# A change to a kernel

A Trainium2 kernel in Tile for eight cores. Each change is traced through the code before it is run; then its result is given, and at the end why.

## The inputs

From the reference program:

~~~python
kernel_name = 'mk_audio_tower_d1_tok_audfeat1024_r4_acee5c'
~~~

The reference program's inputs, by name, type and shape, before any split over the cores:

~~~text
x: bfloat16 [128, 125, 256]
L0_tok_Wv: bfloat16 [256, 256]
L0_tok_bv: bfloat16 [256]
L0_tok_Wo: bfloat16 [256, 256]
L0_tok_bo: bfloat16 [256]
L0_tok_decay_w: bfloat16 [32]
L0_attn_log_dt: bfloat16 [256]
L0_attn_log_A_real: bfloat16 [256, 32]
L0_attn_A_imag: bfloat16 [256, 32]
L0_attn_C: bfloat16 [256, 32, 2]
L0_attn_D: bfloat16 [256]
L0_ffn_rW1: bfloat16 [256, 1024]
L0_ffn_rb1: bfloat16 [1024]
L0_ffn_rW2: bfloat16 [1024, 1024]
L0_ffn_rb2: bfloat16 [1024]
L0_ffn_rW3: bfloat16 [1024, 8]
L0_ffn_rb3: bfloat16 [8]
L0_ffn_eW1: bfloat16 [8, 256, 1024]
L0_ffn_eb1: bfloat16 [8, 1024]
L0_ffn_eW2: bfloat16 [8, 1024, 256]
L0_ffn_eb2: bfloat16 [8, 256]
~~~

## The kernel

This version passes the check below. Lines that stand in the diff are not repeated here, as marked.

~~~python
import math
from contextlib import ExitStack
import numpy as np
import concourse.bass as bass
from concourse import mybir
F32 = mybir.dt.float32
F16 = mybir.dt.float16
BF16 = mybir.dt.bfloat16
ALU = mybir.AluOpType
ACT = mybir.ActivationFunctionType
AX = mybir.AxisListType
T_IN = 125
T = 126
D = 256
NB = 16
E = 8
CAP = 19
H = 1024
GB = 4
NG = NB // GB
GT = GB * T
SL = E * CAP
MAGIC = 12582912.0
TWO_PI = 6.2831850
KSC = 512.0
def input_shard_spec():
    ax = ("core_a", "core_b", "hbm")
    return {
        "x": (ax, None, None),
        "L0_attn_log_dt": (ax,),
        "L0_attn_log_A_real": (ax, None),
        "L0_attn_A_imag": (ax, None),
        "L0_attn_C": (ax, None, None),
        "L0_attn_D": (ax,),
    }
def _consts():
    f = np.arange(T) + 0.5
    ang = 2 * np.pi * np.outer(np.arange(T), f) / (2 * T)
    fc, fs = np.cos(ang), -np.sin(ang)
    c16 = np.zeros((128, 2 * 128 + 4 * T), np.float16)
    c16[:, 0:128] = np.eye(128)
    c16[:T, 128:128 + T] = np.triu(np.ones((T, T)), 1)
    c16[:T, 256:] = np.concatenate([fc, fs, fc.T, fs.T], axis=1)
    cf = np.zeros((128, 32 + T), np.float32)
    cf[:, 0:19] = np.arange(CAP) - 1000.0
    cf[:, 19] = -0.5
    cf[:, 20] = math.pi / 2
    for q in range(4):
        cf[32 * q:32 * q + 32, 24 + q] = 1.0
    cf[:, 32:] = np.arange(T)
    sel = np.kron(np.eye(4), np.ones((1, 32)))
    return c16, cf, sel
def kernel(tc, ins, outs):
    nc = tc.nc
    out = outs[0]
    import ml_dtypes
    bf = ml_dtypes.bfloat16
    c16_np, cf_np, sel_np = _consts()
    c_f16 = nc.inline_tensor(c16_np, name="c_f16")
    c_bf = nc.inline_tensor(np.eye(128).astype(bf), name="c_bf")
    c_f = nc.inline_tensor(cf_np, name="c_f")
    c_s = nc.inline_tensor(sel_np.astype(bf), name="c_s")
    c_z = nc.inline_tensor(np.zeros((256,), bf), name="c_z")
    x = ins["x"]
    g_ = lambda k: ins["L0_" + k]
    V = nc.vector
    mult, add, sub = ALU.mult, ALU.add, ALU.subtract
    with (
        tc.sbuf_pool(name="cst", bufs=1) as cp,
        tc.sbuf_pool(name="wrk", bufs=2) as wp,
        tc.psum_pool(name="ps", bufs=1) as pp,
        tc.tile_pool(name="dr", bufs=1, space=bass.MemoryType.DRAM) as dp,
        ExitStack() as late_stack,
    ):
        ph_stack = ExitStack()
        ph = ph_stack.enter_context(tc.sbuf_pool(name="ph", bufs=1))
        def se_ps(shape, dt=F32, name="se"):
            return pp.tile(shape, dt, name=name, tag="se", bufs=4)
        def mm_ps(shape, dt=F32, name="mm"):
            return pp.tile(shape, dt, name=name, tag="mm", bufs=3)
        def tp_ps(shape, dt, name="tp"):
            return pp.tile(shape, dt, name=name, tag="tp", bufs=1)
        ld = nc.sync.dma_start
        la = ph.tile([128, 8], BF16, name="la")
        ai = ph.tile([128, 8], BF16, name="ai")
        cc_ = ph.tile([128, 8, 2], BF16, name="cc_")
        ldt = ph.tile([4, 8], BF16, name="ldt")
        sel = ph.tile([4, 128], BF16, name="sel")
        cfs = cp.tile([128, 32 + T], F32, name="cfs")
        wbuf = dp.tile([288], BF16, name="wbuf")
# ... lines 91 to 131 stand in the diff
        ld(brow[80:96], g_("ffn_eb2")[:, :].rearrange("e (m p) -> (e m) p", p=128))
# ... lines 133 to 149 stand in the diff
        cnt = [0]
        def S():
# ... lines 152 to 161 stand in the diff
        th_b, na_b, rr = bt("th_b"), bt("na_b"), bt("rr")
# ... lines 163 to 185 stand in the diff
        V.tensor_scalar(ee, em, 1.0, None, add)
        V.tensor_tensor(den, eA, eA, mult)
        V.tensor_tensor(t3, ai[:], ai[:], mult)
        V.tensor_tensor(den, den, t3, add)
        V.reciprocal(den, den)
        V.tensor_scalar(den, den, 2.0 * KSC, None, mult)
        V.tensor_tensor(cr, cc_[:, :, 0], den, mult)
        V.tensor_tensor(ci, cc_[:, :, 1], den, mult)
        V.tensor_tensor(t2, s1, s1, mult)
        V.tensor_tensor(t2, t2, ee, mult)
        V.scalar_tensor_tensor(zr, t2, -2.0, em, mult, add)
        V.tensor_tensor(zi, ee, sb_, mult)
        V.tensor_tensor(t1, zi, ai[:], mult)
        V.tensor_tensor(t2, zr, eA, mult)
        V.tensor_tensor(wr_, t1, t2, sub)
        V.tensor_tensor(t3, zi, eA, mult)
        V.tensor_tensor(t4, zr, ai[:], mult)
        V.scalar_tensor_tensor(wi_, t3, -1.0, t4, mult, sub)
        V.tensor_tensor(t1, cr, wr_, mult)
        V.tensor_tensor(t2, ci, wi_, mult)
        V.tensor_tensor(CR, t1, t2, sub)
        V.tensor_tensor(t3, cr, wi_, mult)
        V.tensor_tensor(t4, ci, wr_, mult)
        V.scalar_tensor_tensor(CI, t3, -1.0, t4, mult, sub)
        crb = ph.tile([128, 8, 4], F16, name="crb")
        cib = ph.tile([128, 8, 4], F16, name="cib")
# ... lines 212 to 273 stand in the diff
        def evac_relu(dst, src, bias):
            ev[0] += 1
            if ev[0] % 2:
                nc.scalar.activation(dst, src, ACT.Relu, bias=bias)
            else:
                nc.vector.tensor_scalar(dst, src, bias, 0.0, ALU.add, ALU.max)
        def evac_copy(dst, src):
            ev[0] += 1
            if ev[0] % 2:
                nc.scalar.copy(dst, src)
            else:
                nc.vector.tensor_copy(dst, src)
        def ln(src, norm_src, dst, nm):
            st = wp.tile([T, 2, 6], F32, name="st" + nm)
            mv = wp.tile([T, 2, 2], F32, name="mv" + nm)
            rs = wp.tile([T, 2], F32, name="rs" + nm)
            for i in range(2):
                V.bn_stats(st[:, i], src[:, i])
                V.bn_aggr(mv[:, i], st[:, i])
            G.tensor_scalar(rs[:], mv[:, :, 1], 1e-5, None, add)
            G.tensor_tensor(rs[:], rs[:], cfs[:T, 19:20].to_broadcast([T, 2]), ALU.pow)
            for i in range(2):
# ... lines 296 to 329 stand in the diff
            V.tensor_tensor(pa[:].rearrange("p a b d -> p (a b) d"), us_, ks[:, 0].unsqueeze(1).to_broadcast([T, 4, D]), mult)
# ... lines 331 to 352 stand in the diff
                ps = mm_ps([128, GT], name="l1")
# ... lines 354 to 365 stand in the diff
                for k in range(8):
                    nc.tensor.matmul(lp[:, i], lhsT=h2[:, k, i * T:(i + 1) * T], rhs=rw3[:, k], start=False, stop=(k == 7), skip_group_check=True)
            lg = wp.tile([T, GB, E], F32, name="lg")
            V.tensor_copy(lg[:], lp[:])
            m8 = wp.tile([T, GB, 8], F32, name="m8")
            for i in range(GB):
                V.max(m8[:, i], lg[:, i])
            mask = wp.tile([T, GB, E], F16, name="mask")
            V.tensor_tensor(mask[:], lg[:], m8[:, :, 1:2].to_broadcast([T, GB, E]), ALU.is_ge)
# ... lines 375 to 387 stand in the diff
            Gt = wp.tile([T, GB, E, CAP], F16, name="G")
# ... lines 389 to 439 stand in the diff
                for i in range(2):
# ... lines 441 to 447 stand in the diff
                        nc.tensor.matmul(op[:, i], lhsT=GTt[:, 2 * c + i, hf], rhs=es[:, i, hf].rearrange("p a d -> p (a d)"), start=(hf == 0), stop=(hf == 1))
                b0 = g * GB + 2 * c
                og = lt.tile([T, 2, D], BF16, name="og")
                V.tensor_tensor(og[:], op[:], h_sb[:, b0:b0 + 2], add)
                every = lt.tile([T, 8, 2 * D], BF16, name="every")
                with tc.collective(replica_groups=[list(range(8))], shared_outs=[every[:]], sems=1) as cc:
                    cc.remote_dma_broadcast_einops(
                        every[:], og[:].rearrange("p b d -> p (b d)"), remote_sem=cc.sems[0], repeat="R p f -> S p R f"
                    )
                    cc.wait_inc(cc.sems[0], 16, acquire=[every[:]])
                for r in range(8):
                    nc.sync.dma_start(
# ... lines 460 to 489 stand in the diff
~~~

## The check

Each version is built for the chip and then run in the instruction-level simulator with its race detector on. The run must end, and the outputs must be finite and agree with the reference within bounds. A version can fail by a data race, a semaphore race, a deadlock, NaN or inf, wrong values, a read of memory that it has not written, or a refusal by the build. The simulator fills memory that was never written with NaN and refuses most reads of bytes that still belong to an earlier tile. Tile gives a tile its slot at its first write; tiles of one tag take their slots in the order in which the code first writes them, while other ready work may be reordered; a deadlock over slots is found when the kernel is built.

## Change 1, to the kernel above

~~~diff
--- before.py
+++ after.py
@@ -91,41 +91,42 @@
         wb = wbuf[:]
         w_in = g_("tok_decay_w")
         flat = lambda k, off, dims: bass.AP(g_(k), off, dims)
-        nc.scalar.dma_start(ldt[:], flat("attn_log_dt", 0, [[1, 4], [4, 8]]))
-        nc.scalar.dma_start(la[:], flat("attn_log_A_real", 0, [[1, 128], [128, 8]]))
-        nc.scalar.dma_start(ai[:], flat("attn_A_imag", 0, [[1, 128], [128, 8]]))
-        nc.scalar.dma_start(cc_[:], flat("attn_C", 0, [[2, 128], [256, 8], [1, 2]]))
-        ld(sel[:], c_s[:, :])
-        ld(cfs[:], c_f[:, :])
         zs = c_z[0:125]
-        ld(bass.AP(wb.tensor, wb.offset, [[157, 2], [1, 125]]), bass.AP(zs.tensor, 0, [[125, 2], [1, 125]]))
-        ld(wbuf[125:157], w_in[:])
-        x_sb = ph.tile([T_IN, NB, D], BF16, name="x_sb")
-        ld(x_sb[:, 0:GB], x[0:GB].rearrange("b t d -> t b d"))
+        wo = ph.tile([128, 2, D], BF16, name="wo")
+        wv = ph.tile([128, 2, D], BF16, name="wv")
         idb = cp.tile([128, 128], BF16, name="idb")
-        ld(idb[:], c_bf[:, :])
-        wo = ph.tile([128, 2, D], BF16, name="wo")
-        ld(wo[:], g_("tok_Wo")[:, :].rearrange("(a p) k -> p a k", p=128))
-        wv = ph.tile([128, 2, D], BF16, name="wv")
-        ld(wv[:], g_("tok_Wv")[:, :].rearrange("(a p) d -> p a d", p=128))
         wt = cp.tile([T_IN, T], BF16, name="wt")
         wtr = ph.tile([T_IN, T], BF16, name="wtr")
-        nc.scalar.dma_start(wtr[:], bass.AP(wb.tensor, wb.offset + 32, [[1, T_IN], [1, T]]))
+        x_sb = ph.tile([T_IN, NB, D], BF16, name="x_sb")
         c16 = cp.tile([128, 256 + 4 * T], F16, name="c16")
-        ld(c16[:], c_f16[:, :])
         idh = c16[:, 0:128]
         ustr = c16[:, 128:256]
         dft = [c16[:T, 256 + i * T:256 + (i + 1) * T] for i in range(4)]
         rows = ph.tile([1, 640], BF16, name="rows")
-        ld(rows[:, 0:256], g_("tok_bo")[:].unsqueeze(0))
-        ld(rows[:, 256:288], g_("attn_D")[:].unsqueeze(0))
-        ld(rows[:, 512:544], w_in[:].unsqueeze(0))
-        ld(rows[:, 544:552], g_("ffn_rb3")[:].unsqueeze(0))
         bvc = ph.tile([128, 2], BF16, name="bvc")
-        ld(bvc[:], g_("tok_bv")[:].rearrange("(a p) -> p a", p=128))
+        brow = ph.tile([96, 128], BF16, name="brow")
+        nc.scalar.dma_start(ldt[:], flat("attn_log_dt", 0, [[1, 4], [4, 8]]))
+        ld(sel[:], c_s[:, :])
+        nc.scalar.dma_start(la[:], flat("attn_log_A_real", 0, [[1, 128], [128, 8]]))
+        ld(cfs[:], c_f[:, :])
+        nc.scalar.dma_start(ai[:], flat("attn_A_imag", 0, [[1, 128], [128, 8]]))
+        ld(bass.AP(wb.tensor, wb.offset, [[157, 2], [1, 125]]), bass.AP(zs.tensor, 0, [[125, 2], [1, 125]]))
+        ld(wbuf[125:157], w_in[:])
+        ld(idb[:], c_bf[:, :])
+        ld(wo[:], g_("tok_Wo")[:, :].rearrange("(a p) k -> p a k", p=128))
+        ld(wv[:], g_("tok_Wv")[:, :].rearrange("(a p) d -> p a d", p=128))
+        ld(x_sb[:, 0:GB], x[0:GB].rearrange("b t d -> t b d"))
+        nc.scalar.dma_start(wtr[:], bass.AP(wb.tensor, wb.offset + 32, [[1, T_IN], [1, T]]))
+        ld(cc_[:], flat("attn_C", 0, [[2, 128], [256, 8], [1, 2]]))
+        ld(c16[:], c_f16[:, :])
+        gl = nc.gpsimd.dma_start
+        gl(bvc[:], g_("tok_bv")[:].rearrange("(a p) -> p a", p=128))
+        gl(rows[:, 0:256], g_("tok_bo")[:].unsqueeze(0))
+        gl(rows[:, 512:544], w_in[:].unsqueeze(0))
+        gl(rows[:, 256:288], g_("attn_D")[:].unsqueeze(0))
         for g in range(1, NG):
             ld(x_sb[:, g * GB:(g + 1) * GB], x[g * GB:(g + 1) * GB].rearrange("b t d -> t b d"))
-        brow = ph.tile([96, 128], BF16, name="brow")
+        ld(rows[:, 544:552], g_("ffn_rb3")[:].unsqueeze(0))
         ld(brow[0:8], g_("ffn_rb1")[:].rearrange("(m p) -> m p", p=128))
         ld(brow[8:16], g_("ffn_rb2")[:].rearrange("(m p) -> m p", p=128))
         ld(brow[16:80], g_("ffn_eb1")[:, :].rearrange("e (m p) -> (e m) p", p=128))
@@ -133,17 +134,20 @@
         rw1 = cp.tile([128, 2, H], BF16, name="rw1")
         ld(rw1[:], g_("ffn_rW1")[:, :].rearrange("(k p) h -> p k h", p=128))
         rw2 = cp.tile([128, 8, H], BF16, name="rw2")
-        for k in range(8):
-            ld(rw2[:, k], g_("ffn_rW2")[k * 128:(k + 1) * 128, :])
         rw3 = cp.tile([128, 8, E], BF16, name="rw3")
-        ld(rw3[:], g_("ffn_rW3")[:, :].rearrange("(k p) e -> p k e", p=128))
         ew1 = cp.tile([128, E, 2, H], BF16, name="ew1")
         ew2 = cp.tile([128, E, 8, D], BF16, name="ew2")
-        for e in range(E):
-            ld(ew1[:, e], g_("ffn_eW1")[e].rearrange("(k p) h -> p k h", p=128))
-            ld(ew2[:, e], g_("ffn_eW2")[e].rearrange("(k p) d -> p k d", p=128))
+        def load_big():
+            V.tensor_copy(rw2[0:1, 0, 0:1], ksl[0:1, 0:1])
+            for k in range(8):
+                ld(rw2[:, k], g_("ffn_rW2")[k * 128:(k + 1) * 128, :])
+            ld(rw3[:], g_("ffn_rW3")[:, :].rearrange("(k p) e -> p k e", p=128))
+            for e in range(E):
+                ld(ew1[:, e], g_("ffn_eW1")[e].rearrange("(k p) h -> p k h", p=128))
+                ld(ew2[:, e], g_("ffn_eW2")[e].rearrange("(k p) d -> p k d", p=128))
         ones = cp.tile([1, 128], F16, name="ones")
         V.memset(ones[:], 1.0)
+        G = nc.gpsimd
         dtp = se_ps([128, 8], name="dtp")
         nc.tensor.matmul(dtp[:], lhsT=sel[:], rhs=ldt[:], start=True, stop=True)
         sp = ph.tile([128, 28, 8], F32, name="sp")
@@ -152,10 +156,10 @@
             cnt[0] += 1
             return sp[:, cnt[0] - 1]
         dt, eA, na, b, th, tau = S(), S(), S(), S(), S(), S()
+        nc.scalar.activation(dt, dtp[:], ACT.Exp)
         nc.scalar.activation(eA, la[:], ACT.Exp)
-        nc.scalar.activation(dt, dtp[:], ACT.Exp)
+        V.tensor_tensor(na, eA, dt, mult)
         V.scalar_tensor_tensor(th, ai[:], 1.0 / (2 * math.pi), dt, mult, mult)
-        V.tensor_tensor(na, eA, dt, mult)
         BIG = [128, 8, T]
         lg_ = cfs[:, 32:32 + T].unsqueeze(1).to_broadcast(BIG)
         bt = lambda nm, d=F32: ph.tile(BIG, d, name=nm)
@@ -163,23 +167,42 @@
         fr, ab = th_b, rr
         en, cs, sn = bt("en", F16), bt("cs", F16), bt("sn", F16)
         vr, vi = cs, sn
+        G.tensor_tensor(na_b[:], na.unsqueeze(2).to_broadcast(BIG), lg_, mult)
         V.tensor_tensor(th_b[:], th.unsqueeze(2).to_broadcast(BIG), lg_, mult)
-        nc.gpsimd.tensor_tensor(na_b[:], na.unsqueeze(2).to_broadcast(BIG), lg_, mult)
         nc.scalar.activation(tau, na, ACT.Tanh, scale=0.5)
+        fr1, s1, sb_ = S(), S(), S()
+        V.tensor_scalar(fr1, th, MAGIC, MAGIC, add, sub)
         V.tensor_scalar(rr[:], th_b[:], MAGIC, MAGIC, add, sub)
+        V.tensor_tensor(fr1, th, fr1, sub)
         V.tensor_tensor(fr[:], th_b[:], rr[:], sub)
+        woT = ph.tile([128, 2, D], BF16, name="woT")
+        wtp = tp_ps([128, 2, D], BF16)
+        for a in range(2):
+            for k in range(2):
+                nc.tensor.transpose(wtp[:, k, a * 128:(a + 1) * 128], wo[:, a, k * 128:(k + 1) * 128], idb[:])
+        nc.scalar.copy(woT[:], wtp[:])
         nc.scalar.activation(en[:], na_b[:], ACT.Exp, scale=-1.0)
         V.scalar_tensor_tensor(ab[:], fr[:], -1.0, fr[:], mult, ALU.max)
+        wr0 = wtr[:]
+        V.tensor_copy(wt[:], bass.AP(wr0.tensor, wr0.offset + T - 1, [list(wr0.ap[0]), [-1, T]]))
+        wcp = mm_ps([128, 2, D], name="wcp")
+        for dch in range(2):
+            for k in range(2):
+                nc.tensor.matmul(
+                    wcp[:, dch], lhsT=wv[:, k, dch * 128:(dch + 1) * 128], rhs=woT[:, k],
+                    start=(k == 0), stop=(k == 1),
+                )
+        wct = ph.tile([128, 2, D], F16, name="wct")
+        bcp = mm_ps([1, D], name="bcp")
+        for k in range(2):
+            nc.tensor.matmul(bcp[:], lhsT=bvc[:, k:k + 1], rhs=woT[:, k], start=(k == 0), stop=(k == 1))
         nc.scalar.activation(sn[:], fr[:], ACT.Sin, scale=TWO_PI)
-        nc.scalar.activation(cs[:], ab[:], ACT.Sin, scale=-TWO_PI, bias=cfs[:, 20:21])
-        fr1, s1, sb_ = S(), S(), S()
-        V.tensor_scalar(fr1, th, MAGIC, MAGIC, add, sub)
-        V.tensor_tensor(fr1, th, fr1, sub)
         nc.scalar.activation(s1, fr1, ACT.Sin, scale=TWO_PI / 2)
         nc.scalar.activation(sb_, fr1, ACT.Sin, scale=TWO_PI)
+        nc.scalar.activation(cs[:], ab[:], ACT.Sin, scale=-TWO_PI, bias=cfs[:, 20:21])
+        nc.scalar.copy(wct[:], wcp[:])
         em, ee, zr, zi, t1, t2, t3, t4, den = S(), S(), S(), S(), S(), S(), S(), S(), S()
         cr, ci, wr_, wi_, CR, CI = S(), S(), S(), S(), S(), S()
-        G = nc.gpsimd
         V.tensor_scalar(t1, tau, 1.0, None, add)
         V.reciprocal(t1, t1)
         V.scalar_tensor_tensor(em, tau, -2.0, t1, mult, mult)
@@ -212,62 +235,44 @@
         mq = cfs[:, 24:28].unsqueeze(1).to_broadcast([128, 8, 4])
         V.tensor_tensor(crb[:], CR.unsqueeze(2).to_broadcast([128, 8, 4]), mq, mult)
         V.tensor_tensor(cib[:], CI.unsqueeze(2).to_broadcast([128, 8, 4]), mq, mult)
-        V.tensor_tensor(vr[:], en[:], cs[:], mult)
-        V.tensor_tensor(vi[:], en[:], sn[:], mult)
-        ktp = se_ps([T, 32], name="ktp")
-        for hh in range(8):
-            o = ktp[:, 4 * hh:4 * hh + 4]
-            nc.tensor.matmul(o, lhsT=vr[:, hh], rhs=crb[:, hh], start=True, stop=False)
-            nc.tensor.matmul(o, lhsT=vi[:, hh], rhs=cib[:, hh], start=False, stop=True)
-        kts = ph.tile([T, 32], F16, name="kts")
-        V.tensor_scalar(kts[:], ktp[:], 1.0 / KSC, None, mult)
-        V.scalar_tensor_tensor(kts[0:1], ktp[0:1], 1.0 / KSC, rows[:, 256:288], mult, add)
-        khp = se_ps([T, 2, 32], name="khp")
-        for c in range(2):
-            nc.tensor.matmul(khp[:, c], lhsT=dft[c], rhs=kts[:], start=True, stop=True)
-        ksl = ph.tile([T, 64], F16, name="ksl")
-        V.tensor_scalar(ksl[:], khp[:].rearrange("p c h -> p (c h)"), 1.0 / T, None, mult)
-        ksa = ph.tile([T, 8, 64], F16, name="ksa")
-        with tc.collective(replica_groups=[list(range(8))], shared_outs=[ksa[:]], sems=1) as cc:
-            cc.remote_dma_broadcast_einops(ksa[:], ksl[:], remote_sem=cc.sems[0], repeat="R p f -> S p R f")
-            cc.wait_inc(cc.sems[0], 16, acquire=[ksa[:]])
-        ks = ph.tile([T, 2, D], F16, name="ks")
-        V.tensor_copy(ks[:].rearrange("p c (r h) -> p c r h", r=8), ksa[:].rearrange("p r (c h) -> p c r h", c=2))
-        wr0 = wtr[:]
-        V.tensor_copy(wt[:], bass.AP(wr0.tensor, wr0.offset + T - 1, [list(wr0.ap[0]), [-1, T]]))
-        woT = ph.tile([128, 2, D], BF16, name="woT")
-        wtp = tp_ps([128, 2, D], BF16)
-        for a in range(2):
-            for k in range(2):
-                nc.tensor.transpose(wtp[:, k, a * 128:(a + 1) * 128], wo[:, a, k * 128:(k + 1) * 128], idb[:])
-        nc.scalar.copy(woT[:], wtp[:])
-        wcp = mm_ps([128, 2, D], name="wcp")
-        for dch in range(2):
-            for k in range(2):
-                nc.tensor.matmul(
-                    wcp[:, dch], lhsT=wv[:, k, dch * 128:(dch + 1) * 128], rhs=woT[:, k],
-                    start=(k == 0), stop=(k == 1),
-                )
-        wct = ph.tile([128, 2, D], F16, name="wct")
-        nc.scalar.copy(wct[:], wcp[:])
-        bcp = mm_ps([1, D], name="bcp")
-        for k in range(2):
-            nc.tensor.matmul(bcp[:], lhsT=bvc[:, k:k + 1], rhs=woT[:, k], start=(k == 0), stop=(k == 1))
         sw = ph.tile([1, 1], F32, name="sw")
         V.tensor_reduce(sw[:], rows[:, 512:544], AX.X, add)
-        bc2 = ph.tile([1, 2, D], F16, name="bc2")
-        V.scalar_tensor_tensor(bc2[:, 0], bcp[:], sw[:], rows[:, 0:256], mult, add)
-        G.tensor_copy(bc2[:, 1], bc2[:, 0])
-        btp = tp_ps([128, 96], BF16)
-        nc.tensor.transpose(btp[:], brow[:], idb[:96, :96])
+        bc = ph.tile([1, D], F16, name="bc")
+        V.scalar_tensor_tensor(bc[:], bcp[:], sw[:], rows[:, 0:256], mult, add)
+        V.tensor_tensor(vi[:], en[:], sn[:], mult)
+        V.tensor_tensor(vr[:], en[:], cs[:], mult)
+        ksl = ph.tile([T, 64], F16, name="ksl")
+        ksa = ph.tile([T, 8, 64], F16, name="ksa")
+        ks = ph.tile([T, 2, D], F16, name="ks")
+        def k_spectrum():
+            ktp = mm_ps([T, 32], name="ktp")
+            for hh in range(8):
+                o = ktp[:, 4 * hh:4 * hh + 4]
+                nc.tensor.matmul(o, lhsT=vr[:, hh], rhs=crb[:, hh], start=True, stop=False)
+                nc.tensor.matmul(o, lhsT=vi[:, hh], rhs=cib[:, hh], start=False, stop=True)
+            kts = ph.tile([T, 32], F16, name="kts")
+            V.tensor_scalar(kts[:], ktp[:], 1.0 / KSC, None, mult)
+            V.scalar_tensor_tensor(kts[0:1], ktp[0:1], 1.0 / KSC, rows[:, 256:288], mult, add)
+            khp = mm_ps([T, 2, 32], name="khp")
+            for c in range(2):
+                nc.tensor.matmul(khp[:, c], lhsT=dft[c], rhs=kts[:], start=True, stop=True)
+            V.tensor_scalar(ksl[:], khp[:].rearrange("p c h -> p (c h)"), 1.0 / T, None, mult)
+            with tc.collective(replica_groups=[list(range(8))], shared_outs=[ksa[:]], sems=1) as cc:
+                cc.remote_dma_broadcast_einops(ksa[:], ksl[:], remote_sem=cc.sems[0], repeat="R p f -> S p R f")
+                cc.wait_inc(cc.sems[0], 16, acquire=[ksa[:]])
+        def ks_merge():
+            V.tensor_copy(ks[:].rearrange("p c (r h) -> p c r h", r=8), ksa[:].rearrange("p r (c h) -> p c r h", c=2))
         bia = cp.tile([128, 96], F32, name="bia")
-        nc.scalar.copy(bia[:], btp[:])
         nb1 = cp.tile([128, E, 8], F32, name="nb1")
-        G.tensor_scalar(nb1[:].rearrange("p e m -> p (e m)"), bia[:, 16:80], -1.0, None, mult)
         b1h = cp.tile([128, E, 8], F16, name="b1h")
-        G.tensor_copy(b1h[:].rearrange("p e m -> p (e m)"), bia[:, 16:80])
         rb3 = cp.tile([1, GB, E], F16, name="rb3")
-        V.tensor_copy(rb3[:], rows[:, 544:552].unsqueeze(1).to_broadcast([1, GB, E]))
+        def biases():
+            btp = tp_ps([128, 96], BF16)
+            nc.tensor.transpose(btp[:], brow[:], idb[:96, :96])
+            nc.scalar.copy(bia[:], btp[:])
+            G.tensor_scalar(nb1[:].rearrange("p e m -> p (e m)"), bia[:, 16:80], -1.0, None, mult)
+            G.tensor_copy(b1h[:].rearrange("p e m -> p (e m)"), bia[:, 16:80])
+            G.tensor_copy(rb3[:], rows[:, 544:552].unsqueeze(1).to_broadcast([1, GB, E]))
         h_sb = cp.tile([T, NB, D], F32, name="h_sb")
         usa = ph.tile([T, 8, 2, 2, D], F16, name="usa")
         ev = [0]
@@ -296,34 +301,35 @@
                 V.tensor_scalar(dst[:, i], norm_src[:, i], mv[:, i, 0:1], rs[:, i:i + 1], sub, mult)
         ztok = {}
         zTs = {}
-        def stage_a(c):
-            b0 = 2 * c
+        lt = None
+        def a1(c):
             sT = wp.tile([128, 2, 2, T], F16, name="sT")
             sps = se_ps([128, 2, 2, T], name="sps")
             for k in range(2):
                 for i in range(2):
-                    nc.tensor.matmul(sps[:, k, i], lhsT=x_sb[:, b0 + i, k * 128:(k + 1) * 128], rhs=wt[:], start=True, stop=True)
+                    nc.tensor.matmul(sps[:, k, i], lhsT=x_sb[:, 2 * c + i, k * 128:(k + 1) * 128], rhs=wt[:], start=True, stop=True)
             nc.scalar.copy(sT[:], sps[:])
+            return sT
+        def a2(c, sT):
             hp = se_ps([T, 2, D], name="hp")
-            nc.tensor.matmul(hp[:], lhsT=ones[:, :T], rhs=bc2[:], start=True, stop=False, skip_group_check=True)
             for i in range(2):
+                nc.tensor.matmul(hp[:, i], lhsT=ones[:, :T], rhs=bc[:], start=True, stop=False)
                 for k in range(2):
-                    nc.tensor.matmul(hp[:, i], lhsT=sT[:, k, i], rhs=wct[:, k], start=False, stop=(k == 1), skip_group_check=True)
-            hs = h_sb[:, b0:b0 + 2]
+                    nc.tensor.matmul(hp[:, i], lhsT=sT[:, k, i], rhs=wct[:, k], start=False, stop=(k == 1))
+            hs = h_sb[:, 2 * c:2 * c + 2]
             nc.scalar.copy(hs, hp[:])
             u = wp.tile([T, 2, D], F16, name="u")
             ln(hp, hs, u, "a")
+            return u
+        def a3(c, u):
             for q in range(2):
-                up = se_ps([T, 2, D], name="up")
+                up = mm_ps([T, 2, D], name="up")
                 nc.tensor.matmul(up[:], lhsT=dft[q], rhs=u[:], start=True, stop=True)
-                nc.scalar.copy(usa[:, c, q], up[:])
-        def stage_b(c):
-            b0 = 2 * c
-            g = c // 2
-            if c % 2 == 0:
-                ztok[g] = wp.tile([T, GB, D], F16, name="zt", bufs=4)
-                zTs[g] = wp.tile([128, 2, GT], F16, name="zT")
-            zt, zT = ztok[g], zTs[g]
+                if q:
+                    V.tensor_copy(usa[:, c, q], up[:])
+                else:
+                    nc.scalar.copy(usa[:, c, q], up[:])
+        def b1(c):
             us_ = usa[:, c].rearrange("p a b d -> p (a b) d")
             pa = ph.tile([T, 2, 2, D], F16, name="pa", bufs=2)
             pb = ph.tile([T, 2, 2, D], F16, name="pb", bufs=2)
@@ -331,22 +337,45 @@
             V.tensor_tensor(pb[:].rearrange("p a b d -> p (a b) d"), us_, ks[:, 1].unsqueeze(1).to_broadcast([T, 4, D]), mult)
             yr = ph.tile([T, 2, D], F16, name="yr", bufs=2)
             yi = ph.tile([T, 2, D], F16, name="yi", bufs=2)
+            G.tensor_tensor(yi[:], pa[:, 1], pb[:, 0], add)
             V.tensor_tensor(yr[:], pa[:, 0], pb[:, 1], sub)
-            G.tensor_tensor(yi[:], pa[:, 1], pb[:, 0], add)
+            return yr, yi
+        def b2(c, y):
+            g = c // 2
+            if c % 2 == 0:
+                ztok[g] = wp.tile([T, GB, D], F16, name="zt", bufs=4)
+                zTs[g] = wp.tile([128, 2, GT], F16, name="zT", bufs=3)
             yp = se_ps([T, 2, D], name="yp")
-            nc.tensor.matmul(yp[:], lhsT=dft[2], rhs=yr[:], start=True, stop=False)
-            nc.tensor.matmul(yp[:], lhsT=dft[3], rhs=yi[:], start=False, stop=True)
-            hs = h_sb[:, b0:b0 + 2]
+            nc.tensor.matmul(yp[:], lhsT=dft[2], rhs=y[0][:], start=True, stop=False)
+            nc.tensor.matmul(yp[:], lhsT=dft[3], rhs=y[1][:], start=False, stop=True)
+            hs = h_sb[:, 2 * c:2 * c + 2]
             V.tensor_tensor(hs, yp[:], hs, add)
             o = 2 * (c % 2)
-            ln(hs, hs, zt[:, o:o + 2], "b")
+            ln(hs, hs, ztok[g][:, o:o + 2], "b")
+        def b3(c):
+            g = c // 2
+            zt, zT = ztok[g], zTs[g]
+            o = 2 * (c % 2)
             tp = tp_ps([128, 2, 2, T], F16)
             for k in range(2):
                 for i in range(2):
                     nc.tensor.transpose(tp[:, k, i], zt[:, o + i, k * 128:(k + 1) * 128], idh[:T, :T])
             nc.scalar.copy(zT[:, :, o * T:(o + 2) * T], tp[:].rearrange("p k b t -> p k (b t)"))
-        rt = {}
-        def stage_r(g):
+        def gen_b(cs_):
+            ys = {}
+            n = len(cs_)
+            for j in range(n + 2):
+                if j < n:
+                    ys[j] = b1(cs_[j])
+                    yield
+                if 0 <= j - 1 < n:
+                    b2(cs_[j - 1], ys[j - 1])
+                    yield
+                if 0 <= j - 2 < n:
+                    b3(cs_[j - 2])
+                    yield
+        h2s = {}
+        def gen_r(g):
             zT = zTs[g]
             h1 = wp.tile([128, 8, GT], F16, name="h1", bufs=1)
             for m in range(8):
@@ -354,12 +383,23 @@
                 for k in range(2):
                     nc.tensor.matmul(ps[:], lhsT=rw1[:, k, m * 128:(m + 1) * 128], rhs=zT[:, k], start=(k == 0), stop=(k == 1))
                 evac_relu(h1[:, m], ps[:], bia[:, m:m + 1])
+                yield
             h2 = wp.tile([128, 8, GT], F16, name="h2", bufs=1)
+            h2s[g] = h2
             for m in range(8):
                 ps = mm_ps([128, GT], name="l2")
                 for k in range(8):
                     nc.tensor.matmul(ps[:], lhsT=rw2[:, k, m * 128:(m + 1) * 128], rhs=h1[:, k], start=(k == 0), stop=(k == 7))
-                evac_relu(h2[:, m], ps[:], bia[:, 8 + m:9 + m])
+                    if k in (1, 3, 5):
+                        yield
+                if g < 2:
+                    nc.scalar.activation(h2[:, m], ps[:], ACT.Relu, bias=bia[:, 8 + m:9 + m])
+                else:
+                    evac_relu(h2[:, m], ps[:], bia[:, 8 + m:9 + m])
+                yield
+        rt = {}
+        def gen_post(g):
+            h2 = h2s[g]
             lp = tp_ps([T, GB, E], F32, name="lp")
             nc.tensor.matmul(lp[:], lhsT=ones[:, :T], rhs=rb3[:], start=True, stop=False, skip_group_check=True)
             for i in range(GB):
@@ -375,13 +415,14 @@
             V.tensor_tensor(lg[:], lg[:], m8[:, :, 0:1].to_broadcast([T, GB, E]), ALU.subtract)
             ex = wp.tile([T, GB, E], F32, name="ex")
             nc.scalar.activation(ex[:], lg[:], ACT.Exp)
+            yield
+            pp_ = tp_ps([T, GB, E], F32, name="pos")
+            nc.tensor.matmul(pp_[:], lhsT=ustr[:T, :T], rhs=mask[:], start=True, stop=True)
             sm = wp.tile([T, GB], F32, name="smx")
             V.tensor_reduce(sm[:], ex[:], AX.X, ALU.add)
             V.reciprocal(sm[:], sm[:])
             gate = wp.tile([T, GB, E], F16, name="gate")
             V.tensor_tensor(gate[:], ex[:], sm[:].unsqueeze(2).to_broadcast([T, GB, E]), ALU.mult)
-            pp_ = tp_ps([T, GB, E], F32, name="pos")
-            nc.tensor.matmul(pp_[:], lhsT=ustr[:T, :T], rhs=mask[:], start=True, stop=True)
             pm = wp.tile([T, GB, E], F32, name="pm")
             V.scalar_tensor_tensor(pm[:], mask[:], -1000.0, pp_[:], ALU.mult, ALU.add)
             P = wp.tile([T, GB, E, CAP], F16, name="P")
@@ -389,51 +430,69 @@
             pmb = pm[:].rearrange("p b e -> p (b e)").unsqueeze(2).to_broadcast([T, GB * E, CAP])
             gtb = gate[:].rearrange("p b e -> p (b e)").unsqueeze(2).to_broadcast([T, GB * E, CAP])
             V.tensor_tensor(P[:].rearrange("p b e s -> p (b e) s"), pmb, cfs[:T, 0:19].unsqueeze(1).to_broadcast([T, GB * E, CAP]), ALU.is_equal)
-            nc.gpsimd.tensor_tensor(Gt[:].rearrange("p b e s -> p (b e) s"), P[:].rearrange("p b e s -> p (b e) s"), gtb, ALU.mult)
+            G.tensor_tensor(Gt[:].rearrange("p b e s -> p (b e) s"), P[:].rearrange("p b e s -> p (b e) s"), gtb, ALU.mult)
             rt[g] = (P, Gt)
-        def stage_e(g):
+            yield
+        xds, gts, eos = {}, {}, {}
+        def gen_head(g):
             P, Gt = rt[g]
-            xd = lt.tile([128, 2, E, GB, CAP], F16, name="xd")
+            xd = xds[g] = lt.tile([128, 2, E, GB, CAP], F16, name="xd")
             zt = ztok[g]
-            for k in range(2):
-                for c in range(2):
+            for c in range(2):
+                for k in range(2):
                     dpp = se_ps([128, 2, E, CAP], name="dpp")
                     for i in range(2):
                         b = 2 * c + i
                         nc.tensor.matmul(dpp[:, i], lhsT=zt[:, b, k * 128:(k + 1) * 128], rhs=P[:, b].rearrange("p e s -> p (e s)"), start=True, stop=True)
                     evac_copy(xd[:, k, :, 2 * c:2 * c + 2, :], dpp[:].rearrange("p b e s -> p e b s"))
-            GTt = lt.tile([76, GB, 2, T], F16, name="GT")
+                    yield
+            GTt = gts[g] = lt.tile([76, GB, 2, T], F16, name="GT")
             gp = tp_ps([76, GB, 2, T], F16)
             for i in range(GB):
                 for hf in range(2):
                     nc.tensor.transpose(gp[:, i, hf], Gt[:, i, 4 * hf:4 * hf + 4].rearrange("p e s -> p (e s)"), idh[:T, :T])
             evac_copy(GTt[:], gp[:])
-            eo = lt.tile([128, 2, GB, E, CAP], F16, name="eo")
-            NSL = GB * CAP
+            yield
+        NSL = GB * CAP
+        def gen_e(g):
+            xd = xds[g]
+            eo = eos[g] = lt.tile([128, 2, GB, E, CAP], F16, name="eo")
+            hids = {}
+            def l1(e, mh):
+                if mh == 0:
+                    hids[e] = lt.tile([128, 8, NSL], F16, name="hid", bufs=3)
+                hid = hids[e]
+                hps = mm_ps([128, 4, NSL], name="hps")
+                for m4 in range(4):
+                    m = mh * 4 + m4
+                    for k in range(2):
+                        nc.tensor.matmul(hps[:, m4], lhsT=ew1[:, e, k, m * 128:(m + 1) * 128], rhs=xd[:, k, e].rearrange("p b s -> p (b s)"), start=(k == 0), stop=(k == 1))
+                if mh == 0:
+                    V.tensor_tensor(hid[:, 0:4], hps[:], nb1[:, e, 0:4].unsqueeze(2).to_broadcast([128, 4, NSL]), ALU.max)
+                else:
+                    for m4 in range(4):
+                        m = 4 + m4
+                        nc.scalar.activation(hid[:, m], hps[:, m4], ACT.Relu, bias=bia[:, 16 + e * 8 + m:17 + e * 8 + m])
+            def l2(e, dch):
+                hid = hids[e]
+                eps_ = se_ps([128, GB, CAP], name="eps")
+                for k in range(8):
+                    nc.tensor.matmul(eps_[:].rearrange("p b s -> p (b s)"), lhsT=ew2[:, e, k, dch * 128:(dch + 1) * 128], rhs=hid[:, k], start=(k == 0), stop=(k == 7))
+                V.tensor_scalar(eo[:, dch, :, e], eps_[:], ec[:, e, dch:dch + 1], None, ALU.add)
+            l1(0, 0)
+            yield
+            l1(0, 1)
+            yield
             for e in range(E):
-                hid = lt.tile([128, 8, NSL], F16, name="hid")
-                for mh in range(2):
-                    hps = se_ps([128, 4, NSL], name="hps")
-                    for m4 in range(4):
-                        m = mh * 4 + m4
-                        for k in range(2):
-                            nc.tensor.matmul(hps[:, m4], lhsT=ew1[:, e, k, m * 128:(m + 1) * 128], rhs=xd[:, k, e].rearrange("p b s -> p (b s)"), start=(k == 0), stop=(k == 1))
-                    if mh == 0:
-                        V.tensor_tensor(hid[:, 0:4], hps[:], nb1[:, e, 0:4].unsqueeze(2).to_broadcast([128, 4, NSL]), ALU.max)
-                    else:
-                        for m4 in range(4):
-                            m = 4 + m4
-                            nc.scalar.activation(hid[:, m], hps[:, m4], ACT.Relu, bias=bia[:, 16 + e * 8 + m:17 + e * 8 + m])
-                eps_ = se_ps([128, 2, GB, CAP], name="eps")
-                for dch in range(2):
-                    for k in range(8):
-                        nc.tensor.matmul(eps_[:, dch].rearrange("p b s -> p (b s)"), lhsT=ew2[:, e, k, dch * 128:(dch + 1) * 128], rhs=hid[:, k], start=(k == 0), stop=(k == 7))
-                for dch in range(2):
-                    bcol = ec[:, e, dch:dch + 1]
-                    if dch:
-                        nc.scalar.activation(eo[:, dch, :, e], eps_[:, dch], ACT.Identity, bias=bcol)
-                    else:
-                        V.tensor_scalar(eo[:, dch, :, e], eps_[:, dch], bcol, None, ALU.add)
+                for q in range(2):
+                    if e + 1 < E:
+                        l1(e + 1, q)
+                        yield
+                for q in range(2):
+                    l2(e, q)
+                    yield
+        def gen_tail(g):
+            eo, GTt = eos[g], gts[g]
             for c in range(2):
                 et = tp_ps([76, 2, 2, 2, 128], F16)
                 es = lt.tile([76, 2, 2, 2, 128], F16, name="es")
@@ -441,7 +500,9 @@
                     for hf in range(2):
                         for dch in range(2):
                             nc.tensor.transpose(et[:, i, hf, dch], eo[:, dch, 2 * c + i, 4 * hf:4 * hf + 4].rearrange("p e s -> p (e s)"), idh[:])
-                evac_copy(es[:], et[:])
+                nc.scalar.copy(es[:, 0], et[:, 0])
+                V.tensor_copy(es[:, 1], et[:, 1])
+                yield
                 op = se_ps([T, 2, D], name="op")
                 for i in range(2):
                     for hf in range(2):
@@ -460,30 +521,70 @@
                         out[r * NB + b0:r * NB + b0 + 2].rearrange("b t d -> t b d"),
                         every[:, r].rearrange("p (b d) -> p b d", b=2),
                     )
-        def stage_init_e():
+                yield
+        ec = cp.tile([128, E, 2], F32, name="ec")
+        def gen_init_e():
             ecp = se_ps([128, E, 2], name="ecp")
             for e in range(E):
                 for dch in range(2):
                     for k in range(4):
                         nc.tensor.matmul(ecp[:, e, dch:dch + 1], lhsT=ew2[:, e, k, dch * 128:(dch + 1) * 128], rhs=b1h[:, e, k:k + 1], start=(k == 0), stop=(k == 3))
             V.tensor_tensor(ec[:].rearrange("p e d -> p (e d)"), ecp[:].rearrange("p e d -> p (e d)"), bia[:, 80:96], add)
-        ec = cp.tile([128, E, 2], F32, name="ec")
-        for c in range(8):
-            stage_a(c)
-        stage_b(0)
-        stage_b(1)
-        stage_r(0)
-        stage_b(2)
-        stage_b(3)
-        stage_r(1)
-        for c in range(4, 8):
-            stage_b(c)
-        ph_stack.close()
-        lt = late_stack.enter_context(tc.sbuf_pool(name="late", bufs=2, reuse_waits="tile"))
-        stage_init_e()
-        stage_e(0)
-        stage_r(2)
-        stage_e(1)
-        stage_r(3)
-        stage_e(2)
-        stage_e(3)
+            yield
+        def gen_swap():
+            nonlocal lt
+            ph_stack.close()
+            lt = late_stack.enter_context(tc.sbuf_pool(name="late", bufs=2, reuse_waits="tile"))
+            yield
+        def seq(*fs):
+            for f in fs:
+                yield from f()
+        def weave(main, bg, every, first=0):
+            for n, _ in enumerate(main):
+                if bg is not None and n >= first and (n - first) % every == 0:
+                    next(bg, None)
+        def drain(bg):
+            for _ in bg:
+                pass
+        sT_, u_ = {}, {}
+        for j in range(8 + 3):
+            if j < 8:
+                sT_[j] = a1(j)
+            if j == 1:
+                k_spectrum()
+                load_big()
+            if 0 <= j - 3 < 8:
+                a3(j - 3, u_.pop(j - 3))
+            if 0 <= j - 1 < 8:
+                u_[j - 1] = a2(j - 1, sT_.pop(j - 1))
+            if j == 6:
+                biases()
+            if j == 8:
+                ks_merge()
+        bb = gen_b(list(range(8)))
+        for _ in range(3 * 2 + 1):
+            next(bb)
+        weave(gen_r(0), bb, 6, 2)
+        b_rest = bb
+        bb = seq(lambda: b_rest, lambda: gen_post(0), gen_init_e, gen_swap, lambda: gen_head(0))
+        weave(gen_r(1), bb, 2)
+        drain(bb)
+        bb = gen_post(1)
+        weave(gen_e(0), bb, 8, 2)
+        drain(bb)
+        bb = seq(lambda: gen_tail(0), lambda: gen_head(1))
+        weave(gen_r(2), bb, 4, 2)
+        drain(bb)
+        bb = gen_post(2)
+        weave(gen_e(1), bb, 8, 2)
+        drain(bb)
+        bb = seq(lambda: gen_tail(1), lambda: gen_head(2))
+        weave(gen_r(3), bb, 4, 2)
+        drain(bb)
+        bb = seq(lambda: gen_post(3), lambda: gen_head(3))
+        weave(gen_e(2), bb, 4, 2)
+        drain(bb)
+        bb = gen_tail(2)
+        weave(gen_e(3), bb, 4, 2)
+        drain(bb)
+        drain(gen_tail(3))
~~~

### Trace

1. The hunks, in order.
   - Loads: reordered between the sync, scalar and GpSimd queues. `bvc` and three parts of `rows` move to `gl`; `cc_` moves to sync.
   - Big loads: `rw2`, `rw3`, `ew1`, `ew2` go into `load_big()`, behind a one-element copy from `ksl` into `rw2`.
   - Setup math: reordered; `wtp`, `wcp`, `bcp` move earlier; `bc2` [1,2,D] becomes `bc` [1,D].
   - `ktp`, `khp`: tag `se` to tag `mm`, inside `k_spectrum()`. `ks_merge()` and `biases()` become functions.
   - Stage a: split into `a1`, `a2`, `a3`; `up` moves to `mm`.
   - Stage b: becomes `b1`, `b2`, `b3` driven by `gen_b`; `zT` gets `bufs=3`.
   - Stage r: becomes `gen_r` plus `gen_post`, with yields. `h1` and `h2` stay at `bufs=1`.
   - Stage e: becomes `gen_head`, `gen_e`, `gen_tail`; `hps` moves to `mm`, `eps` becomes [128,GB,CAP], `hid` gets 3 buffers.
   - Driver: straight calls become `weave` and `drain`.

2. Loads. Who writes each new read? `rows[:, 512:544]`, `rows[:, 0:256]` and `rows[:, 256:288]` are written by `gl`, and `rows[:, 544:552]` by `ld`, all before their readers in code. None of the moved DMAs touches PSUM, and the `gl` ones go from BF16 parameters to BF16 tiles. `wtr` reads `wbuf` after its three pieces were written in code, and the dependency is tracked. Closed.

3. `load_big`. It is called at `j == 1`, after `k_spectrum()` has written `ksl`, so `ksl[0:1, 0:1]` is written. The first `rw2` DMA overwrites the copied element. `rw2` is first read in `gen_r(0)`, much later. Closed.

4. Setup math. `S()` is called 6 + 3 + 9 + 6 = 24 times against 28 columns. `G = nc.gpsimd` now stands before `G.tensor_tensor(na_b[:], ...)`, whose operands are all SBUF. `wcp` is 2*256*4 = 2048 bytes, one bank; its `dch = 0` group ends before `dch = 1` starts. The Trainium skill's PSUM page says a start clears bits and not data, so the finished half survives. `hp` in `a2` follows the same form: group `i = 0` closes before `i = 1` starts. Closed.

5. Stage a trips. Are two buffers enough for `sT` and `u`?
   - j=1: `a1(1)`, then `a2(0)`; two `sT` are alive.
   - j=3: `a3(0)` reads `u` 0 before `a2(2)` writes `u` 2 into its slot.
   - j=10: `a3(7)` is the last.

   `ks_merge()` at j=8 precedes all of stage b, and `biases()` at j=6 precedes stage r. Closed.

6. `gen_b` against `gen_r(0)`. `gen_r(0)` reads `rhs=zT[:, k]`, all GT = 4*126 = 504 columns. These come from `zT[:, :, o * T:(o + 2) * T]` in `b3`: `b3(0)` writes columns 0..251 and `b3(1)` writes 252..503. Have both run before `gen_r(0)`? The driver makes `3 * 2 + 1` = 7 calls of `next(bb)`. The yields of `gen_b` are:
   - j=0: b1(0) is #1.
   - j=1: b1(1) is #2, b2(0) is #3.
   - j=2: b1(2) is #4, b2(1) is #5, b3(0) is #6.
   - j=3: b1(3) is #7, b2(2) is #8, b3(1) is #9.

   After seven calls `b3(0)` has run and `b3(1)` has not.

7. Can the weave supply it in time? `weave(gen_r(0), bb, 6, 2)` runs the main segment first and calls `bg` at n = 2, 8, 14, 20, 26, 32, 38. The `l1` segments are n = 0..7. The call at n=2 gives b2(2); the call at n=8 gives b3(1), after the eighth `l1` segment and the first `l2` part. So all eight `l1` trips, with k = 0 and 1, read columns 252..503 of `zTs[0]` before any instruction in the code writes them. Could reordering rescue it? The tracked dependency runs from code order: the read comes first, and the later write of `b3(1)` is ordered after it as write-after-read. It cannot be moved ahead of the read.

8. What is in those bytes? `zTs[0]` is the first tile of tag `zT` in the pool `wrk`, which is opened once and holds its own slots. Its slot is taken at the first write, `b3(0)`, so no earlier `zT` tile used it. The second half was never written, and the simulator holds NaN there. This is a read of unwritten memory on every schedule.

9. The same place for group 1. The `r(0)` weave makes 7 calls, #8 to #14, ending with b2(4) at j=5. `b3(3)` is #15. `weave(gen_r(1), bb, 2)` runs segment n=0 before its first call, so `l1` m=0 of group 1 also reads `zTs[1]` columns 252..503 unwritten. From m=1 on they are written. A second instance of the same fault.

10. Could a slot deadlock at build come before it? `h2` has `bufs=1`. In `gen_r(1)`, `h2[1]` is first written at n=11, while `gen_post(0)`, which still reads `h2[0]`, first runs after the ten remaining `gen_b` yields, at n=20. The `h2[1]` evacuation waits for the release of `h2[0]`. The `l2` tiles of m = 0, 1, 2 then hold the three `mm` banks. `gen_post(0)` needs `h2[0]`, `rw3` and the `tp` bank, and the `tp` tiles just before its own come from stage b, which uses `se` and `tp` only. Nothing in that chain waits on `mm` or on `h2[1]`. As ready work may be scheduled past a blocked instruction, it can be taken ahead and release `h2[0]`. It is tight but no cycle appears.

11. Other slots. `zTs[3]`, first written by `b3(6)`, reuses the slot of `zTs[0]`, whose readers in `r(0)` come earlier in code. `lp`, `pos`, `gp` and `et` each finish inside one segment of the single `tp` bank, and are read before the yield. PSUM stays at 4 + 3 + 1 = 8 banks.

12. Late pool. `gen_swap` runs after `b_rest` is exhausted, so `usa`, `ks`, `pa` and `pb` are done with, and `lt` is set before `gen_head(0)`. With two buffers, `xd` 2 reuses `xd` 0 after `gen_e(0)`, `GT` 2 follows `gen_tail(0)`, and `P` 2 follows `gen_head(0)`. `ec` is written in `gen_init_e` before `gen_e(0)`. Closed.

13. Weighing. The certain fault, met first, is the moving operand `zT[:, k]` in `gen_r(0)`, half of which is unwritten because seven `next` calls stop two yields short of `b3(1)`. If the simulator lets the NaN bytes through instead of reporting the read, the symptom would be NaN in `h1`; the cause is a read of never-written memory. The `h2` ordering is only a remote deadlock possibility. The forecast is a failure by reading unwritten memory.

Verdict before the run: it reads memory that it has not written, or goes out of bounds (chance of passing: 4 in 100).

### Result

The version read memory that it had not written, or went out of bounds.

~~~text
concourse.bass_interp.WorkerFailure: Worker process crashed during simulation: 2 (exit code 1), 3 (exit code 1), 5 (exit code 1), 6 (exit code 1), 8 (exit code 1)
Worker 2 raised RuntimeError: Attempt to read data for sbuf tensor zT_593 (id: 101) accessed memory that's partially uninitialized
(The other workers' errors are in this exception's `raised`, and on stderr.)
~~~

## Trying a fix

Steps 6 to 8 found this fault: the partially uninitialized `zT_593` fits `zTs[0]`, read by `gen_r(0)` with only `b3(0)` written. The message names no columns. The prologue must reach yield 9; counting there also cures the second instance of step 9.

~~~diff
--- before.py
+++ after.py
@@ -563,5 +563,5 @@
                 ks_merge()
         bb = gen_b(list(range(8)))
-        for _ in range(3 * 2 + 1):
+        for _ in range(3 * 3):
             next(bb)
         weave(gen_r(0), bb, 6, 2)
~~~

Nine calls end after `b3(1)`, so all 504 columns precede `gen_r(0)`. Its seven background calls then reach yield 16, past `b3(3)` at 15, before `gen_r(1)`. No tile grows. `gen_post(0)` moves from n = 20 to n = 16 but still follows the first write of `h2[1]` at n = 11. The build passed with the wider gap, so a slot deadlock is unlikely; a race or another fault that the first one hid remains possible. Chance of passing: 85 in 100.

The patched version passed the check.

The run confirms that nine calls remove the report and that no slot deadlock, race or wrong value follows in the simulator; the patched version was not run on a chip. The patch cures both places, group 0 and group 1, though no run tested the second alone. It gives up only the weaving of `b2(2)` and `b3(1)` into `gen_r(0)`; that weave still resumes `bb` seven times. No other printed place needs mending.

## Why change 1 failed

The rule that decides the case comes from the code and the check: dependencies follow code order, so a later write cannot supply an earlier read, and a matmul may not read never-written memory as its moving operand. Before the change, `stage_b(0)` and `stage_b(1)` ran to their ends before `stage_r(0)`, so both halves of `zT` were written.

A chip would be harmed by the same order: the first router layer would multiply whatever bytes lay in those columns (not run).

The trace in hindsight. The forecast was right, by the real cause. Steps 6 and 7 decided it. Step 10 rested on a guess about the scheduler ("it can be taken ahead"). Because the run reached simulation, the build found no slot deadlock there, and the patched version keeps the same shape: `h2` of group 1 is first written at n = 11, with `gen_post(0)` first resumed after n = 16. The second fault, in step 9, recounts: `b3(3)` is yield 15 and only 14 had run. In the patched version 16 have run by the end of `gen_r(0)`. The message does not show that fault separately.

To carry over. When straight calls become interleaved generators, number the producer's yields and compare the one that completes the bytes read with the resumptions made before the first consumer segment that reads them. A tile that two producer steps fill half each needs both counted.
